# A change to a kernel

A Trainium2 kernel in raw Bass. Each change is traced through the code before it is run; then its result is given, and at the end why.

## The inputs

From the reference program:

~~~python
kernel_name = 'mk_gnn_preln_d1_gnn_r32_8821ce'
_drawn_inputs = setup_inputs
def setup_inputs(seed: int=0):
    np.random.seed(seed)
    _w = jnp.asarray
    def _rec_inputs():
        import jax
        import jax.numpy as jnp
        _gk = jax.random.key(seed)
        x = -0.000202 + 1 * jax.random.normal(jax.random.fold_in(_gk, 1), (50000, 128), jnp.float32)
        src = jax.random.randint(jax.random.fold_in(_gk, 2), (25000,), 0, 50000, jnp.int32)
        dst = jnp.minimum((50000 * jax.random.uniform(jax.random.fold_in(_gk, 3), (25000,)) ** 2.0).astype(jnp.int32), 49999)
        _o = jnp.argsort(dst, stable=True)
        src = src[_o]
        dst = dst[_o]
        edge_attr_32 = 0.000196303 + 1.00016 * jax.random.normal(jax.random.fold_in(_gk, 11), (25000, 32), jnp.float32)
        return (x, src, dst, edge_attr_32)
    x, src, dst, edge_attr_32 = _rec_inputs()
    def _L0_gnn_setup():
        import jax, jax.numpy as jnp
        import numpy as np
        N = 50000
        E = 25000
        NODE_DIM = 128
        EDGE_DIM = 32
        HIDDEN = 128
        def _linear_params(key, fan_in, fan_out):
            kw, kb = jax.random.split(key)
            bound = 1.0 / np.sqrt(fan_in)
            W = jax.random.uniform(kw, (fan_in, fan_out), minval=-bound, maxval=bound, dtype=jnp.float32)
            b = jax.random.uniform(kb, (fan_out,), minval=-bound, maxval=bound, dtype=jnp.float32)
            return (W, b)
        key = jax.random.key(seed)
        ks = jax.random.split(key, 7)
        h = jax.random.normal(ks[0], (N, NODE_DIM), dtype=jnp.float32)
        edge_index = jax.random.randint(ks[1], (2, E), 0, N, dtype=jnp.int64)
        edge_attr = jax.random.normal(ks[2], (E, EDGE_DIM), dtype=jnp.float32)
        Wm1, bm1 = _linear_params(ks[3], 2 * NODE_DIM + EDGE_DIM, HIDDEN)
        Wm2, bm2 = _linear_params(ks[4], HIDDEN, HIDDEN)
        Wu1, bu1 = _linear_params(ks[5], NODE_DIM + HIDDEN, HIDDEN)
        Wu2, bu2 = _linear_params(ks[6], HIDDEN, NODE_DIM)
        return {'h': h, 'edge_attr': edge_attr, 'Wm1': Wm1, 'bm1': bm1, 'Wm2': Wm2, 'bm2': bm2, 'Wu1': Wu1, 'bu1': bu1, 'Wu2': Wu2, 'bu2': bu2, 'edge_index': edge_index}
    _L0_gnn_all = _L0_gnn_setup()
    _L0_gnn_in = {k: v for k, v in _L0_gnn_all.items() if k in ('Wm1', 'bm1', 'Wm2', 'bm2', 'Wu1', 'bu1', 'Wu2', 'bu2')}
    del _L0_gnn_all
    return {'x': x, 'src': src, 'dst': dst, 'edge_attr_32': edge_attr_32, 'L0_gnn_Wm1': _L0_gnn_in['Wm1'], 'L0_gnn_bm1': _L0_gnn_in['bm1'], 'L0_gnn_Wm2': _L0_gnn_in['Wm2'], 'L0_gnn_bm2': _L0_gnn_in['bm2'], 'L0_gnn_Wu1': _L0_gnn_in['Wu1'], 'L0_gnn_bu1': _L0_gnn_in['bu1'], 'L0_gnn_Wu2': _L0_gnn_in['Wu2'], 'L0_gnn_bu2': _L0_gnn_in['bu2']}
def setup_inputs(seed=0):
    import zlib
    import numpy as np
    out = dict(_drawn_inputs(seed))
    spreads = {}
    factors = {'edge_attr_32': 8.0,
     'L0_gnn_Wm1': 6.792,
     'L0_gnn_bm1': 25.389,
     'L0_gnn_Wm2': 4.96,
     'L0_gnn_bm2': 33.164,
     'L0_gnn_bu1': 6.228,
     'L0_gnn_bu2': 4.107}
    for name, (base, spread) in spreads.items():
        noise = np.random.default_rng([zlib.crc32(name.encode()), seed]).standard_normal(out[name].shape)
        drawn = base * np.exp(spread * noise) if base else spread * noise
        out[name] = jnp.asarray(drawn.astype(out[name].dtype))
    for name, factor in factors.items():
        out[name] = (out[name] * factor).astype(out[name].dtype)
    return out
~~~

## The kernel

This version passes the check below. Parts that the changes do not touch are left out, as marked.

~~~python
from contextlib import ExitStack
import numpy as np
import concourse.bass as bass
from concourse import mybir
F32 = mybir.dt.float32
F32R = mybir.dt.float32r
I32 = mybir.dt.int32
ALU = mybir.AluOpType
ACT = mybir.ActivationFunctionType
AX_X = mybir.AxisListType.X
P = 128
N, E, D, DE = 50000, 25000, 128, 32
W = 4 * P
STEPS = -(-E // W)
ET = 4 * STEPS
SPARE = 3
GROUPS = -(-N // W)
LAST = N - W
NEW = (GROUPS - 1) * W
EPS = 1e-5
STAT = 12
TABLE = 18
assert GROUPS == 2 * STEPS and (NEW - LAST) % 4 == 0
def run_steps(eng, total, first, last, unroll, body):
    first, last = -(-first // unroll) * unroll, last // unroll * unroll
    for s in range(first):
        body(s, s % unroll, s // unroll)
    with eng.Fori(first // unroll, last // unroll) as use:
        for slot in range(unroll):
            body(use * unroll + slot, slot, use)
    for s in range(last, total):
        body(s, s % unroll, s // unroll)
def at_least(s, k):
    return not isinstance(s, int) or s >= k
def below(s, k):
    return not isinstance(s, int) or s < k
def build(nc, x, ends, dst_rows, dst_cols, edge_t, wm1, bm1, wm2, bm2, wu1, bu1, wu2, bu2, out):
    with ExitStack() as ctx:
        def sb(name, shape, dt=F32, on=ctx):
            return on.enter_context(nc.sbuf_tensor(name, shape, dt))
        def ps(name, shape, dt=F32):
            return ctx.enter_context(nc.psum_tensor(name, shape, dt))
        def sem(name):
            return ctx.enter_context(nc.semaphore(name))
        ht_d = nc.dram_tensor("ht_scratch", (GROUPS, P, W), F32).ap()
        xh_d = nc.dram_tensor("xh_scratch", (GROUPS, P, W), F32).ap()
        ext_d = nc.dram_tensor("extremes_scratch", (2, ET), F32).ap()
        rng_d = nc.dram_tensor("ranges_scratch", (GROUPS, 2), I32).ap()
        w_src, w_dst, w_msg = sb("w_src", [P, D]), sb("w_dst", [P, D]), sb("w_msg", [P, D])
        w_edge = sb("w_edge", [DE, D])
        w_uh, w_ua, w_out = sb("w_uh", [P, D]), sb("w_ua", [P, D]), sb("w_out", [P, D])
        b_m1, b_m2, b_u1 = sb("b_m1", [P, 1]), sb("b_m2", [P, 1]), sb("b_u1", [P, 1])
        b_out = sb("b_out", [P, W])
# ... lines 54 to 58 left out
        ht_i, xh_i = sb("ht_i", [P, 4, W]), sb("xh_i", [P, 4, W])
        banks = [ps(f"bank{i}", [P, W]) for i in range(8)]
# ... lines 61 to 70 left out
        s_sd = sem("sd_ready")
        s_zv = sem("z_by_vector")
        s_za = sem("z_by_scalar")
        s_xh = sem("xh_ready")
        s_tr = sem("transposed")
        s_ht = sem("ht_ready")
        s_m1, s_m2, s_msg = sem("m1_summed"), sem("m2_summed"), sem("msg_summed")
        s_m1t, s_m2t, s_msgs = sem("m1t_ready"), sem("m2t_ready"), sem("msgs_ready")
        s_sto = [sem(f"scratch_stored{i}") for i in range(2)]
        s_ldh = [sem(f"ht_loaded{i}") for i in range(4)]
        s_ldx = [sem(f"xh_loaded{i}") for i in range(4)]
        s_hot, s_hot_x = sem("onehots_ready"), sem("more_onehots_ready")
        s_hi, s_hi_x = sem("high_parts_ready"), sem("more_high_parts_ready")
        s_lo, s_lo_x = sem("low_parts_ready"), sem("more_low_parts_ready")
        s_used = [sem(f"further_tiles_used{i}") for i in range(2)]
        s_agg = sem("u_summed")
        s_ut = sem("u_ready")
        s_xb = sem("xh_biased")
        s_o = sem("out_summed")
        s_fin = sem("out_ready")
        s_out = [sem(f"out_stored{i}") for i in range(4)]
        def load_group(sp, g, slot):
            sp.dma_start(ht_i[:, slot, :], ht_d[g]).then_inc(s_ldh[slot], 16)
            sp.dma_start(xh_i[:, slot, :], xh_d[g]).then_inc(s_ldx[slot], 16)
        with ExitStack() as one:
            ident = sb("ident", [P, P], on=one)
            ends_all = sb("ends_all", [P, STEPS, 8], I32, on=one)
            ends_now = sb("ends_now", [P, 4, 8], I32, on=one)
            dst_i = sb("dst_i", [P, ET + SPARE], I32, on=one)
            minus_i = sb("minus_i", [P, GROUPS], I32, on=one)
# ... lines 101 to 115 left out
            ht = sb("ht", [P, 2, 4, W], on=one)
# ... lines 117 to 121 left out
            spare = zn[:, 1, :, :].rearrange("p t d -> p (t d)")[0:GROUPS]
            reaches, hit = spare[:, 0:ET], spare[:, ET:2 * ET]
            ahead, behind = spare[:, 2 * ET:3 * ET], spare[:, 3 * ET:4 * ET]
            rows_f = xh_o[0:ET // 2, 0, 0, 0:2 * P].rearrange("q (k e) -> q k e", k=2)
            node_i = xh_o[:, 0, 1, :].bitcast(I32)
            up_i, down_i = xh_o[:, 1, 0, 0:ET].bitcast(I32), xh_o[:, 1, 0, ET:2 * ET].bitcast(I32)
            p_tr, (p_m1, p_m2, p_msg) = banks[0:4], banks[4:7]
            def sync_1(sp):
                sp.dma_start(ends_all[:], ends).then_inc(s_idx, 16)
                sp.dma_start(rows_i[:], dst_rows).then_inc(s_ext, 16)
                def load_nodes(s, slot):
                    if below(s, STEPS - 1):
                        sp.dma_start(xn[:, slot].rearrange("p (h j) d -> p h (j d)", h=2),
                                     x[bass.ds(s * 2 * W, 2 * W), :].rearrange("(h p j) d -> p h (j d)", h=2, p=P)
                                     ).then_inc(s_xn[slot], 16)
                    else:
                        for h, row in enumerate((s * 2 * W, LAST)):
                            sp.dma_start(xn[:, slot, 4 * h:4 * h + 4],
                                         x[row:row + W, :].rearrange("(p j) d -> p j d", p=P)).then_inc(s_xn[slot], 16)
                    sp.dma_start(edge[:, slot], edge_t[:, bass.ds(s * W, W)]).then_inc(s_xn[slot], 16)
                load_nodes(0, 0)
                sp.dma_start(dst_i[:], dst_cols).then_inc(s_ext, 16)
                sp.dma_start(b_m1[:], bm1).then_inc(s_w, 16)
                sp.dma_start(b_m2[:], bm2).then_inc(s_w, 16)
                sp.dma_start(b_u1[:], bu1).then_inc(s_w, 16)
                sp.wait_ge(s_pre, 3)
                for a in range(2):
                    sp.dma_start(ext_d[a].rearrange("(q k) -> q k", k=2), ext[:, a, :]).then_inc(s_ext, 16)
                load_nodes(1, 1)
                sp.wait_ge(s_ext, 64)
                for a in range(2):
                    sp.dma_start(ext_all[:, a, :], ext_d[a].partition_broadcast(P)).then_inc(s_ext, 16)
                for to, of in ((w_src, wm1[0:D]), (w_dst, wm1[D:2 * D]), (w_edge, wm1[2 * D:2 * D + DE]), (w_msg, wm2),
                               (w_ua, wu1[D:2 * D])):
                    sp.dma_start(to[:], of).then_inc(s_w, 16)
                load_nodes(2, 2)
                load_nodes(3, 3)
                for to, of in ((w_uh, wu1[0:D]), (w_out, wu2), (b_out, bu2)):
                    sp.dma_start(to[:], of).then_inc(s_w, 16)
                sp.wait_ge(s_pre, TABLE)
                sp.dma_start(rng_d, rng_i[:]).then_inc(s_rng, 16)
                sp.wait_ge(s_rng, 16)
                sp.dma_start(ranges[:], rng_d.rearrange("(o g) c -> o (g c)", o=1)).then_inc(s_rng, 16)
                def body(s, slot, use):
                    if below(s, STEPS) and at_least(s, 4):
                        sp.wait_ge(s_xh, 2 * (s - 3))
                        sp.wait_ge(s_m1, s - 3)
                        load_nodes(s, slot)
                    if at_least(s, 3):
                        to, half = bass.ds(2 * (s - 3), 2), (slot + 1) % 2
                        sp.wait_ge(s_ht, 4 * (s - 2))
                        sp.dma_start(ht_d[to].rearrange("g p f -> p g f"), ht[:, half, 2:4]).then_inc(s_sto[half], 16)
                        sp.wait_ge(s_xh, 2 * (s - 2))
                        sp.dma_start(xh_d[to].rearrange("g p f -> p g f"), xh_o[:, half]).then_inc(s_sto[half], 16)
                run_steps(sp, STEPS + 3, 4, STEPS - 1, 4, body)
                for g in range(4):
                    load_group(sp, g, g)
                sp.wait_ge(s_rng, 32)
                for half in range(2):
                    sp.wait_ge(s_sto[half], 32 * ((STEPS + 1 - half) // 2))
            def gpsimd_1(pool):
                pool.iota(base_i[:], [[0, 1]], base=0, channel_multiplier=W).then_inc(s_cst, 1)
                pool.iota(up_i, [[1, ET]], base=1, channel_multiplier=0).then_inc(s_cst, 1)
                pool.iota(down_i, [[-1, ET]], base=ET, channel_multiplier=0).then_inc(s_cst, 1)
                pool.iota(node_i, [[1, 4], [4, P]], base=0, channel_multiplier=0).then_inc(s_cst, 1)
                pool.iota(minus_i[:], [[-W, GROUPS]], base=0, channel_multiplier=0).then_inc(s_cst, 1)
                pool.memset(ident[:], 0.0).then_inc(s_cst, 1)
                pool.memset(msgs[:, ET:, :], 0.0).then_inc(s_cst, 1)
                pool.wait_ge(s_idx, 16)
                pool.tensor_copy(ends_now[:, 0], ends_all[:, 0, :]).then_inc(s_cp, 1)
                def body(s, slot, use):
                    pool.wait_ge(s_cp, s + 1)
                    if at_least(s, 4):
                        pool.wait_ge(s_tr, 4 * (s - 3) - 2)
                    if below(s, STEPS - 1):
                        if at_least(s, 3):
                            pool.wait_ge(s_xg[(slot + 1) % 4], 128 * use + (128 if slot == 3 else 0))
                        pool.tensor_copy(ends_now[:, (slot + 1) % 4], ends_all[:, s + 1, :]).then_inc(s_cp, 1)
                    for t in range(8):
                        pool.indirect_dma_start(
                            xg[:, slot, t, :], None, x,
                            bass.IndirectOffsetOnAxis(ap=ends_now[:, slot, t:t + 1], axis=0)).then_inc(s_xg[slot], 16)
                    if not at_least(s, 1):
                        pool.wait_ge(s_cst, 6)
                        pool.affine_select(out=ident[:], in_=ident[:], compare_op=ALU.not_equal, fill=1.0, base=0,
                                           pattern=[[-1, P]], channel_multiplier=1).then_inc(s_cst, 1)
# ... lines 208 to 235 left out
            VECTOR_TILES = 9
            def vector_1(dve):
                steps = [0]
                def did(ins, wait=True):
                    steps[0] += 1
                    ins.then_inc(s_pre, 1)
                    if wait:
                        dve.wait_ge(s_pre, steps[0])
                start_table(dve, did)
                def stat_of_nodes(s, slot, t):
                    dve.bn_stats(bn[:, slot % 2, 8 + t, :], xn[:, slot, t, :])
                def stat_of_ends(s, slot, use):
                    dve.wait_ge(s_xg[slot], 128 * use + 128)
                    for t in range(8):
                        ins = dve.bn_stats(bn[:, slot % 2, t, :], xg[:, slot, t, :])
                    ins.then_inc(s_stat, 1)
                def statistics(s, slot, between):
                    half = slot % 2
# ... lines 254 to 261 left out
                    dve.scalar_tensor_tensor(out=sq[:], in0=diff[:], scalar=0.25, in1=diff[:], op0=ALU.mult,
                                             op1=ALU.mult).then_inc(s_stat, 1)
                    dve.tensor_scalar(mean[:, half], pair[:, :, 0], 0.5, None, ALU.mult).then_inc(s_stat, 1)
                    between(1)
                    dve.wait_ge(s_stat, STAT * s + 5)
                    dve.scalar_tensor_tensor(out=var[:], in0=pair[:, :, 1], scalar=1.0 / D, in1=sq[:], op0=ALU.mult,
                                             op1=ALU.add).then_inc(s_stat, 1)
                    between(2)
                    dve.wait_ge(s_stat, STAT * s + 6)
                    dve.tensor_scalar(veps[:], var[:], EPS, None, ALU.add).then_inc(s_stat, 1)
                    for i in range(3, 6):
                        between(i)
# ... lines 274 to 290 left out
                def x_plus_h(s, slot, h):
                    half = slot % 2
                    dve.scalar_tensor_tensor(
                        out=xh_o[:, half, h, :].rearrange("p (j d) -> p j d", j=4), in0=zn[:, half, 4 * h:4 * h + 4, :],
                        scalar=0.0, in1=xn[:, slot, 4 * h:4 * h + 4, :], op0=ALU.max, op1=ALU.add).then_inc(s_xh, 1)
                def normalise(s, slot):
                    if at_least(s, 2):
                        dve.wait_ge(s_tr, 4 * (s - 1))
                        dve.wait_ge(s_xh, 2 * (s - 1))
                    for t in range(VECTOR_TILES):
                        if t < 8:
                            of = to = xg[:, slot, t, :]
                        else:
                            of, to = xn[:, slot, t - 8, :], zn[:, slot % 2, t - 8, :]
                        ins = dve.tensor_scalar(to, of, mean[:, slot % 2, t:t + 1], rstd[:, slot % 2, t:t + 1],
                                                ALU.subtract, ALU.mult)
                        if t in (3, 7, VECTOR_TILES - 1):
                            ins.then_inc(s_zv, 1)
                def body(s, slot, use):
                    prev, prev2 = (slot - 1) % 4, (slot - 2) % 4
                    if below(s, STEPS):
                        dve.wait_ge(s_xn[slot], 32 * use + 32 + (0 if below(s, STEPS - 1) else 16))
                    def between(i):
                        if i < 8 and below(s, STEPS):
                            stat_of_nodes(s, slot, i)
                        if i == 8 and at_least(s, 2):
                            dve.wait_ge(s_za, 2 * (s - 1))
                            dve.wait_ge(s_zv, 3 * (s - 1))
                            if at_least(s, 4):
                                dve.wait_ge(s_sto[slot % 2], 64 * use + (32 if slot >= 2 else 0) - 32)
                        if i >= 8 and at_least(s, 2):
                            x_plus_h(s - 2, prev2, i - 8)
                    if at_least(s, 1) and below(s, STEPS + 1):
                        statistics(s - 1, prev, between)
                        normalise(s - 1, prev)
                    else:
                        for i in range(10):
                            between(i)
                    if not at_least(s, 1):
                        finish_table(dve, did)
                        assert steps[0] == TABLE
                    if below(s, STEPS):
                        stat_of_ends(s, slot, use)
                run_steps(dve, STEPS + 2, 4, STEPS - 1, 4, body)
            def scalar_1(act):
                act.wait_ge(s_w, 16 * 11)
                def body(s, slot, use):
                    has_norm, has_msg = at_least(s, 1) and below(s, STEPS + 1), at_least(s, 2)
                    prev = (slot - 1) % 4
                    def normalise(tiles):
                        for t in tiles:
                            ins = act.activation(zn[:, prev % 2, t - 8, :], xn[:, prev, t - 8, :], ACT.Identity,
                                                 bias=shift[:, prev % 2, t:t + 1], scale=rstd[:, prev % 2, t:t + 1])
                        ins.then_inc(s_za, 1)
                    def relu(qs):
                        for q in qs:
                            act.wait_ge(s_tr, 4 * (s - 1) + q + 1)
                            act.activation(ht[:, prev % 2, q, :], p_tr[q][:], ACT.Relu).then_inc(s_ht, 1)
                    if has_norm:
                        act.wait_ge(s_stat, STAT * (s - 1) + 7)
                        act.activation(sd[:], veps[:], ACT.Sqrt).then_inc(s_sd, 1)
                    if has_msg:
                        act.wait_ge(s_m1, s - 1)
                        act.activation(m1t[:], p_m1[:], ACT.Relu, bias=b_m1[:]).then_inc(s_m1t, 1)
                    if has_norm:
                        act.wait_ge(s_stat, STAT * (s - 1) + 12)
                        normalise(range(VECTOR_TILES, 12))
                    if has_msg:
                        act.wait_ge(s_m2, s - 1)
                        act.activation(m2t[:], p_m2[:], ACT.Relu, bias=b_m2[:]).then_inc(s_m2t, 1)
                    if has_norm:
                        normalise(range(12, 16))
                    if has_norm:
                        if at_least(s, 3):
                            act.wait_ge(s_sto[prev % 2], 64 * use + (-32, 0, 0, 32)[slot])
                        relu(range(2))
                    if has_msg:
                        act.wait_ge(s_msg, s - 1)
                        act.activation(msgs[:, bass.ds(4 * (s - 2), 4), :], p_msg[:].rearrange("p (j d) -> p j d", j=4),
                                       ACT.Copy).then_inc(s_msgs, 1)
                    if has_norm:
                        relu(range(2, 4))
                run_steps(act, STEPS + 2, 4, STEPS - 1, 4, body)
            def tensor_1(pe):
                pe.wait_ge(s_w, 16 * 11)
                pe.wait_ge(s_cst, 8)
                def transposes(s, slot, qs):
                    for q in qs:
                        pe.wait_ge(s_zv, 3 * s + min(q, 2) + 1)
                        if q >= 2:
                            pe.wait_ge(s_za, 2 * s + q - 1)
                        if at_least(s, 1):
                            pe.wait_ge(s_ht, 4 * (s - 1) + q + 1)
                        for j in range(4):
                            of = xg[:, slot, 4 * q + j, :] if q < 2 else zn[:, slot % 2, 4 * (q - 2) + j, :]
                            ins = pe.transpose(p_tr[q][:, j * P:(j + 1) * P], of, ident[:])
                        ins.then_inc(s_tr, 1)
                def messages(s, slot, use, part):
                    if part == 0:
                        pe.wait_ge(s_ht, 4 * s + 2)
                        pe.wait_ge(s_xn[slot], 32 * use + 32 + (0 if below(s, STEPS - 1) else 16))
                        if at_least(s, 1):
                            pe.wait_ge(s_m1t, s)
                        pe.matmul(p_m1[:], w_src[:], ht[:, slot % 2, 0, :], start=True, stop=False)
                        pe.matmul(p_m1[:], w_dst[:], ht[:, slot % 2, 1, :], start=False, stop=False)
                        pe.matmul(p_m1[:], w_edge[:], edge[:, slot, :], start=False, stop=True).then_inc(s_m1, 1)
                    if part == 1:
                        pe.wait_ge(s_m1t, s + 1)
                        pe.matmul(p_m2[:], w_msg[:], m1t[:], start=True, stop=True).then_inc(s_m2, 1)
                    if part == 2:
                        pe.wait_ge(s_m2t, s + 1)
                        if at_least(s, 1):
                            pe.wait_ge(s_msgs, s)
                        for j in range(4):
                            ins = pe.matmul(p_msg[:, j * D:(j + 1) * D], m2t[:, j * P:(j + 1) * P], w_ua[:],
                                            start=True, stop=True)
                        ins.then_inc(s_msg, 1)
                def body(s, slot, use):
                    prev, prev2 = (slot - 1) % 4, (slot - 2) % 4
                    for part, qs in enumerate(((), (0, 1), (2, 3))):
                        if at_least(s, 2):
                            messages(s - 2, prev2, use - (slot < 2), part)
                        if at_least(s, 1) and below(s, STEPS + 1):
                            transposes(s - 1, prev, qs)
                run_steps(pe, STEPS + 2, 4, STEPS - 1, 4, body)
# ... lines 416 to 418 left out
                block.vector(vector_1)
                block.scalar(scalar_1)
                block.tensor(tensor_1)
        with ExitStack() as two:
            hot = sb("hot", [P, 10, W], F32R, on=two)
            high, low = sb("high", [P, 10, D], F32R, on=two), sb("low", [P, 10, D], F32R, on=two)
            u_t = sb("u_t", [P, 2, W], on=two)
            out_o = sb("out_o", [P, 4, W], on=two)
            p_agg, p_out = banks[0:2], banks[2:4]
            def sync_2(sp):
                def store(g, slot):
                    sp.wait_ge(s_fin, g + 1)
                    if below(g, GROUPS - 1):
                        rows, of = out[bass.ds(g * W, W), :], out_o[:, slot, :]
                    else:
                        rows, of = out[NEW:N, :], out_o[(NEW - LAST) // 4:P, slot, :]
                    sp.dma_start(rows.rearrange("(p j) d -> p (j d)", j=4), of).then_inc(s_out[slot], 16)
                def body(g, slot, use):
                    if below(g, GROUPS) and at_least(g, 4):
                        sp.wait_ge(s_fin, g - 3)
                        load_group(sp, g, slot)
                    if at_least(g, 4):
                        store(g - 4, slot)
                run_steps(sp, GROUPS + 4, 4, GROUPS, 4, body)
                for slot in range(4):
                    sp.wait_ge(s_out[slot], 16 * len(range(slot, GROUPS, 4)))
            class EdgeTiles:
                def __init__(self, eng, name):
                    self.eng = eng
                    self.regs = [eng.alloc_register(f"{name}_range{i}") for i in range(2)]
                    self.count = eng.alloc_register(f"{name}_count")
                    eng.reg_mov(self.count, 0)
                    self.in_pair = [eng.alloc_register(f"{name}_in_pair{i}") for i in range(2)]
                    for count in self.in_pair:
                        eng.reg_mov(count, 1)
                def up_to(self):
                    self.eng.reg_add(self.count, self.count, 1)
                    return self.eng.snap(self.count, min_val=1, max_val=GROUPS * ET)
                def wait_for_slot(self, pair):
                    count = self.in_pair[pair]
                    self.eng.wait_ge(s_used[pair], self.eng.snap(count, min_val=1, max_val=GROUPS * ET))
                    self.eng.reg_add(count, count, 1)
                def visit(self, g, par, regular, more):
                    eng = self.eng
                    eng.load(self.regs, ranges[0:1, bass.ds(g * 2, 2)])
                    lo = eng.snap(self.regs[0], min_val=0, max_val=ET - 2)
                    hi = eng.snap(self.regs[1], min_val=2, max_val=ET)
                    regular(lo, 2 * par, 0)
                    with eng.If(hi > lo + 2):
                        more(lo + 2, 4 + par, None)
                    with eng.If(hi > lo + 3):
                        with eng.Fori(lo + 3, hi, 4) as k:
                            more(k, 6, 0)
                            more(k + 1, 7, 0)
                            with eng.If(hi > k + 2):
                                more(k + 2, 8, 1)
                                more(k + 3, 9, 1)
                    regular(lo + 1, 2 * par + 1, 1)
            def gpsimd_2(pool):
                tiles = EdgeTiles(pool, "pool")
                def body(g, slot, use):
                    def part(k, at):
                        return pool.tensor_tensor(low[:, at, :], msgs[:, k, :], high[:, at, :].bitcast(F32), ALU.subtract)
                    def regular(k, at, n):
                        pool.wait_ge(s_hi, 2 * g + n + 1)
                        part(k, at).then_inc(s_lo, 1)
                    def more(k, at, pair):
                        pool.wait_ge(s_hi_x, tiles.up_to())
                        part(k, at).then_inc(s_lo_x, 1)
                    tiles.visit(g, slot % 2, regular, more)
                    pool.wait_ge(s_ldx[slot], 16 * use + 16)
                    pool.tensor_tensor(xh_i[:, slot, :], xh_i[:, slot, :], b_out[:], ALU.add).then_inc(s_xb, 1)
                run_steps(pool, GROUPS, 4, GROUPS, 4, body)
            def vector_2(dve):
                tiles = EdgeTiles(dve, "dve")
                def onehots(g, slot):
                    def onehot(k, at):
                        return dve.tensor_scalar(hot[:, at, :], node[:], dst_f[:, bass.ds(k, 1)],
                                                 minus_base[:, bass.ds(g, 1)], ALU.subtract, ALU.is_equal)
                    def regular(k, at, n):
                        onehot(k, at).then_inc(s_hot, 1)
                    def more(k, at, pair):
                        if pair is not None:
                            tiles.wait_for_slot(pair)
                        tiles.up_to()
                        onehot(k, at).then_inc(s_hot_x, 1)
                    if at_least(g, 2):
                        dve.wait_ge(s_agg, g - 1)
                    tiles.visit(g, slot % 2, regular, more)
                def finish(g, slot, use):
                    dve.wait_ge(s_o, g + 1)
                    dve.wait_ge(s_xb, g + 1)
                    if at_least(g, 4):
                        dve.wait_ge(s_out[slot], 16 * use)
                    dve.tensor_tensor(out_o[:, slot, :], p_out[slot % 2][:], xh_i[:, slot, :], ALU.add
                                      ).then_inc(s_fin, 1)
                def body(g, slot, use):
                    if below(g, GROUPS):
                        onehots(g, slot)
                    if at_least(g, 2):
                        finish(g - 2, (slot - 2) % 4, use - (slot < 2))
                run_steps(dve, GROUPS + 2, 6, GROUPS, 4, body)
            def scalar_2(act):
                tiles = EdgeTiles(act, "act")
                def high_parts(g, slot):
                    def part(k, at):
                        return act.activation(high[:, at, :], msgs[:, k, :], ACT.Copy)
                    def regular(k, at, n):
                        part(k, at).then_inc(s_hi, 1)
                    def more(k, at, pair):
                        if pair is not None:
                            tiles.wait_for_slot(pair)
                        tiles.up_to()
                        part(k, at).then_inc(s_hi_x, 1)
                    if at_least(g, 2):
                        act.wait_ge(s_agg, g - 1)
                    tiles.visit(g, slot % 2, regular, more)
                def body(g, slot, use):
                    if below(g, GROUPS):
                        high_parts(g, slot)
                    if at_least(g, 1):
                        act.wait_ge(s_agg, g)
                        if at_least(g, 3):
                            act.wait_ge(s_o, g - 2)
                        prev = (slot - 1) % 2
                        act.activation(u_t[:, prev, :], p_agg[prev][:], ACT.Relu, bias=b_u1[:]).then_inc(s_ut, 1)
                run_steps(act, GROUPS + 1, 4, GROUPS, 2, body)
            def tensor_2(pe):
                tiles = EdgeTiles(pe, "pe")
                for pair in range(2):
                    pe.matmul(p_out[0][:, 0:D], w_out[:], w_out[:], start=True, stop=True).then_inc(s_used[pair], 2)
                def sums(g, slot, use):
                    to = p_agg[slot % 2][:]
                    def add(at, stop):
                        pe.matmul(to, low[:, at, :], hot[:, at, :], start=False, stop=False, skip_group_check=True)
                        return pe.matmul(to, high[:, at, :], hot[:, at, :], start=False, stop=stop,
                                         skip_group_check=True)
                    def regular(k, at, n):
                        pe.wait_ge(s_hot, 2 * g + n + 1)
                        pe.wait_ge(s_lo, 2 * g + n + 1)
                        ins = add(at, n == 1)
                        if n == 1:
                            ins.then_inc(s_agg, 1)
                    def more(k, at, pair):
                        count = tiles.up_to()
                        pe.wait_ge(s_hot_x, count)
                        pe.wait_ge(s_lo_x, count)
                        ins = add(at, False)
                        if pair is not None:
                            ins.then_inc(s_used[pair], 1)
                    pe.wait_ge(s_ldh[slot], 16 * use + 16)
                    if at_least(g, 2):
                        pe.wait_ge(s_ut, g - 1)
                    pe.matmul(to, w_uh[:], ht_i[:, slot, :], start=True, stop=False, skip_group_check=True)
                    tiles.visit(g, slot % 2, regular, more)
                def body(g, slot, use):
                    if at_least(g, 2):
                        half = slot % 2
                        pe.wait_ge(s_ut, g - 1)
                        if at_least(g, 4):
                            pe.wait_ge(s_fin, g - 3)
                        for j in range(4):
                            ins = pe.matmul(p_out[half][:, j * D:(j + 1) * D], u_t[:, half, j * P:(j + 1) * P],
                                            w_out[:], start=True, stop=True)
                        ins.then_inc(s_o, 1)
                    if below(g, GROUPS):
                        sums(g, slot, use)
                run_steps(pe, GROUPS + 2, 4, GROUPS, 4, body)
            with nc.Block() as block:
                block.sync(sync_2)
                block.gpsimd(gpsimd_2)
                block.vector(vector_2)
                block.scalar(scalar_2)
                block.tensor(tensor_2)
def kernel(**inputs):
# ... lines 594 to 598 left out
    both = np.stack([np.pad(a, (0, pad)).reshape(STEPS, 4, P) for a in (src, dst)], 1)
# ... lines 600 to 603 left out
    def get(name):
        return np.asarray(inputs["L0_gnn_" + name])
# ... lines 606 to 613 left out
    args = [nc.dram_tensor(k, v.shape, mybir.dt.from_np(v.dtype), kind="ExternalInput").ap() for k, v in arrays.items()]
    out = nc.dram_tensor("out", (N, D), F32, kind="ExternalOutput").ap()
# ... lines 616 to 618 left out
~~~

## The check

Each version is built for the chip and then run in the instruction-level simulator with its race detector on. The run must end, and the outputs must be finite and agree with the reference within bounds. A version can fail by a data race, a semaphore race, a deadlock, NaN or inf, wrong values, a read of memory that it has not written, or a refusal by the build. The simulator fills memory that was never written with NaN and refuses most reads of bytes that still belong to an earlier tile.

## Change 1, to the kernel above

~~~diff
--- before.py
+++ after.py
@@ -74,6 +74,7 @@
         s_xh = sem("xh_ready")
         s_tr = sem("transposed")
         s_ht = sem("ht_ready")
+        s_hus, s_hu = sem("wh_summed"), sem("wh_ready")
         s_m1, s_m2, s_msg = sem("m1_summed"), sem("m2_summed"), sem("msg_summed")
         s_m1t, s_m2t, s_msgs = sem("m1t_ready"), sem("m2t_ready"), sem("msgs_ready")
         s_sto = [sem(f"scratch_stored{i}") for i in range(2)]
@@ -84,13 +85,16 @@
         s_lo, s_lo_x = sem("low_parts_ready"), sem("more_low_parts_ready")
         s_used = [sem(f"further_tiles_used{i}") for i in range(2)]
         s_agg = sem("u_summed")
+        s_sum, s_pre_u = sem("edge_sums_copied"), sem("pre_u_ready")
         s_ut = sem("u_ready")
         s_xb = sem("xh_biased")
+        s_sel, s_bias, s_bias_lo = sem("row_sel_steps"), sem("bias_rows_made"), sem("bias_low_made")
         s_o = sem("out_summed")
         s_fin = sem("out_ready")
         s_out = [sem(f"out_stored{i}") for i in range(4)]
-        def load_group(sp, g, slot):
+        def load_h(sp, g, slot):
             sp.dma_start(ht_i[:, slot, :], ht_d[g]).then_inc(s_ldh[slot], 16)
+        def load_xh(sp, g, slot):
             sp.dma_start(xh_i[:, slot, :], xh_d[g]).then_inc(s_ldx[slot], 16)
         with ExitStack() as one:
             ident = sb("ident", [P, P], on=one)
@@ -125,7 +129,7 @@
             rows_f = xh_o[0:ET // 2, 0, 0, 0:2 * P].rearrange("q (k e) -> q k e", k=2)
             node_i = xh_o[:, 0, 1, :].bitcast(I32)
             up_i, down_i = xh_o[:, 1, 0, 0:ET].bitcast(I32), xh_o[:, 1, 0, ET:2 * ET].bitcast(I32)
-            p_tr, (p_m1, p_m2, p_msg) = banks[0:4], banks[4:7]
+            p_tr, (p_m1, p_m2, p_msg, p_hu) = banks[0:4], banks[4:8]
             def sync_1(sp):
                 sp.dma_start(ends_all[:], ends).then_inc(s_idx, 16)
                 sp.dma_start(rows_i[:], dst_rows).then_inc(s_ext, 16)
@@ -170,12 +174,14 @@
                     if at_least(s, 3):
                         to, half = bass.ds(2 * (s - 3), 2), (slot + 1) % 2
                         sp.wait_ge(s_ht, 4 * (s - 2))
+                        sp.wait_ge(s_hu, s - 2)
                         sp.dma_start(ht_d[to].rearrange("g p f -> p g f"), ht[:, half, 2:4]).then_inc(s_sto[half], 16)
                         sp.wait_ge(s_xh, 2 * (s - 2))
                         sp.dma_start(xh_d[to].rearrange("g p f -> p g f"), xh_o[:, half]).then_inc(s_sto[half], 16)
                 run_steps(sp, STEPS + 3, 4, STEPS - 1, 4, body)
                 for g in range(4):
-                    load_group(sp, g, g)
+                    load_h(sp, g, g)
+                    load_xh(sp, g, g)
                 sp.wait_ge(s_rng, 32)
                 for half in range(2):
                     sp.wait_ge(s_sto[half], 32 * ((STEPS + 1 - half) // 2))
@@ -335,7 +341,8 @@
             def scalar_1(act):
                 act.wait_ge(s_w, 16 * 11)
                 def body(s, slot, use):
-                    has_norm, has_msg = at_least(s, 1) and below(s, STEPS + 1), at_least(s, 2)
+                    has_norm = at_least(s, 1) and below(s, STEPS + 1)
+                    has_msg = at_least(s, 2) and below(s, STEPS + 2)
                     prev = (slot - 1) % 4
                     def normalise(tiles):
                         for t in tiles:
@@ -349,6 +356,9 @@
                     if has_norm:
                         act.wait_ge(s_stat, STAT * (s - 1) + 7)
                         act.activation(sd[:], veps[:], ACT.Sqrt).then_inc(s_sd, 1)
+                    if at_least(s, 3):
+                        act.wait_ge(s_hus, s - 2)
+                        act.activation(ht[:, (slot - 3) % 2, 2, :], p_hu[:], ACT.Copy).then_inc(s_hu, 1)
                     if has_msg:
                         act.wait_ge(s_m1, s - 1)
                         act.activation(m1t[:], p_m1[:], ACT.Relu, bias=b_m1[:]).then_inc(s_m1t, 1)
@@ -361,16 +371,16 @@
                     if has_norm:
                         normalise(range(12, 16))
                     if has_norm:
-                        if at_least(s, 3):
-                            act.wait_ge(s_sto[prev % 2], 64 * use + (-32, 0, 0, 32)[slot])
                         relu(range(2))
                     if has_msg:
                         act.wait_ge(s_msg, s - 1)
                         act.activation(msgs[:, bass.ds(4 * (s - 2), 4), :], p_msg[:].rearrange("p (j d) -> p j d", j=4),
                                        ACT.Copy).then_inc(s_msgs, 1)
                     if has_norm:
+                        if at_least(s, 3):
+                            act.wait_ge(s_sto[prev % 2], 64 * use + (-32, 0, 0, 32)[slot])
                         relu(range(2, 4))
-                run_steps(act, STEPS + 2, 4, STEPS - 1, 4, body)
+                run_steps(act, STEPS + 3, 4, STEPS - 1, 4, body)
             def tensor_1(pe):
                 pe.wait_ge(s_w, 16 * 11)
                 pe.wait_ge(s_cst, 8)
@@ -394,6 +404,10 @@
                         pe.matmul(p_m1[:], w_src[:], ht[:, slot % 2, 0, :], start=True, stop=False)
                         pe.matmul(p_m1[:], w_dst[:], ht[:, slot % 2, 1, :], start=False, stop=False)
                         pe.matmul(p_m1[:], w_edge[:], edge[:, slot, :], start=False, stop=True).then_inc(s_m1, 1)
+                        pe.wait_ge(s_ht, 4 * s + 3)
+                        if at_least(s, 1):
+                            pe.wait_ge(s_hu, s)
+                        pe.matmul(p_hu[:], w_uh[:], ht[:, slot % 2, 2, :], start=True, stop=True).then_inc(s_hus, 1)
                     if part == 1:
                         pe.wait_ge(s_m1t, s + 1)
                         pe.matmul(p_m2[:], w_msg[:], m1t[:], start=True, stop=True).then_inc(s_m2, 1)
@@ -422,7 +436,10 @@
         with ExitStack() as two:
             hot = sb("hot", [P, 10, W], F32R, on=two)
             high, low = sb("high", [P, 10, D], F32R, on=two), sb("low", [P, 10, D], F32R, on=two)
+            pre_u = sb("pre_u", [P, W], on=two)
             u_t = sb("u_t", [P, 2, W], on=two)
+            bias_rows, row_sel = sb("bias_rows", [P, W], F32R, on=two), sb("row_sel", [P, P], F32R, on=two)
+            row_sel_f = sb("row_sel_f", [P, P], on=two)
             out_o = sb("out_o", [P, 4, W], on=two)
             p_agg, p_out = banks[0:2], banks[2:4]
             def sync_2(sp):
@@ -434,9 +451,15 @@
                         rows, of = out[NEW:N, :], out_o[(NEW - LAST) // 4:P, slot, :]
                     sp.dma_start(rows.rearrange("(p j) d -> p (j d)", j=4), of).then_inc(s_out[slot], 16)
                 def body(g, slot, use):
+                    if at_least(g, 3) and below(g, GROUPS - 1):
+                        if slot % 2 == 1:
+                            sp.wait_ge(s_pre_u, 2 * use + slot // 2)
+                        else:
+                            sp.wait_ge(s_agg, g - 2)
+                        load_h(sp, g + 1, (slot + 1) % 4)
                     if below(g, GROUPS) and at_least(g, 4):
                         sp.wait_ge(s_fin, g - 3)
-                        load_group(sp, g, slot)
+                        load_xh(sp, g, slot)
                     if at_least(g, 4):
                         store(g - 4, slot)
                 run_steps(sp, GROUPS + 4, 4, GROUPS, 4, body)
@@ -476,7 +499,14 @@
                     regular(lo + 1, 2 * par + 1, 1)
             def gpsimd_2(pool):
                 tiles = EdgeTiles(pool, "pool")
-                def body(g, slot, use):
+                pool.memset(row_sel_f[:], 0.0).then_inc(s_sel, 1)
+                pool.wait_ge(s_sel, 1)
+                pool.memset(row_sel_f[0:1], 1.0).then_inc(s_sel, 1)
+                pool.memset(row_sel_f[P // 2:P // 2 + 1], 1.0).then_inc(s_sel, 1)
+                pool.wait_ge(s_bias, 1)
+                pool.tensor_tensor(bias_rows[P // 2:P], b_out[P // 2:P], bias_rows[P // 2:P].bitcast(F32), ALU.subtract
+                                   ).then_inc(s_bias_lo, 1)
+                def low_parts(g, slot):
                     def part(k, at):
                         return pool.tensor_tensor(low[:, at, :], msgs[:, k, :], high[:, at, :].bitcast(F32), ALU.subtract)
                     def regular(k, at, n):
@@ -486,9 +516,18 @@
                         pool.wait_ge(s_hi_x, tiles.up_to())
                         part(k, at).then_inc(s_lo_x, 1)
                     tiles.visit(g, slot % 2, regular, more)
-                    pool.wait_ge(s_ldx[slot], 16 * use + 16)
-                    pool.tensor_tensor(xh_i[:, slot, :], xh_i[:, slot, :], b_out[:], ALU.add).then_inc(s_xb, 1)
-                run_steps(pool, GROUPS, 4, GROUPS, 4, body)
+                def body(g, slot, use):
+                    if below(g, GROUPS):
+                        low_parts(g, slot)
+                    prev = (slot - 1) % 4
+                    if slot % 2 == 1:
+                        pool.wait_ge(s_sum, 2 * use + slot // 2 + 1)
+                        pool.wait_ge(s_ldh[prev], 16 * use + 16)
+                        pool.tensor_tensor(pre_u[:], pre_u[:], ht_i[:, prev, :], ALU.add).then_inc(s_pre_u, 1)
+                    elif at_least(g, 2):
+                        pool.wait_ge(s_ldx[prev], 16 * (use - (slot < 1)) + 16)
+                        pool.tensor_tensor(xh_i[:, prev, :], xh_i[:, prev, :], b_out[:], ALU.add).then_inc(s_xb, 1)
+                run_steps(pool, GROUPS + 1, 4, GROUPS, 4, body)
             def vector_2(dve):
                 tiles = EdgeTiles(dve, "dve")
                 def onehots(g, slot):
@@ -505,9 +544,12 @@
                     if at_least(g, 2):
                         dve.wait_ge(s_agg, g - 1)
                     tiles.visit(g, slot % 2, regular, more)
-                def finish(g, slot, use):
+                def finish(g, slot, use, odd_before):
                     dve.wait_ge(s_o, g + 1)
-                    dve.wait_ge(s_xb, g + 1)
+                    if slot % 2 == 1:
+                        dve.wait_ge(s_xb, odd_before + 1)
+                    else:
+                        dve.wait_ge(s_ldx[slot], 16 * use + 16)
                     if at_least(g, 4):
                         dve.wait_ge(s_out[slot], 16 * use)
                     dve.tensor_tensor(out_o[:, slot, :], p_out[slot % 2][:], xh_i[:, slot, :], ALU.add
@@ -515,9 +557,9 @@
                 def body(g, slot, use):
                     if below(g, GROUPS):
                         onehots(g, slot)
-                    if at_least(g, 2):
-                        finish(g - 2, (slot - 2) % 4, use - (slot < 2))
-                run_steps(dve, GROUPS + 2, 6, GROUPS, 4, body)
+                    if at_least(g, 3):
+                        finish(g - 3, (slot - 3) % 4, use - (slot < 3), 2 * use + slot // 2 - 2)
+                run_steps(dve, GROUPS + 3, 8, GROUPS, 4, body)
             def scalar_2(act):
                 tiles = EdgeTiles(act, "act")
                 def high_parts(g, slot):
@@ -533,15 +575,26 @@
                     if at_least(g, 2):
                         act.wait_ge(s_agg, g - 1)
                     tiles.visit(g, slot % 2, regular, more)
+                act.activation(bias_rows[:], b_out[:], ACT.Copy).then_inc(s_bias, 1)
+                act.wait_ge(s_sel, 3)
+                act.activation(row_sel[:], row_sel_f[:], ACT.Copy).then_inc(s_bias, 1)
+                def u_of(g, half, of):
+                    if at_least(g, 2):
+                        act.wait_ge(s_o, g - 1)
+                    act.activation(u_t[:, half, :], of, ACT.Relu, bias=b_u1[:]).then_inc(s_ut, 1)
                 def body(g, slot, use):
                     if below(g, GROUPS):
                         high_parts(g, slot)
-                    if at_least(g, 1):
+                    if slot == 1:
                         act.wait_ge(s_agg, g)
                         if at_least(g, 3):
-                            act.wait_ge(s_o, g - 2)
-                        prev = (slot - 1) % 2
-                        act.activation(u_t[:, prev, :], p_agg[prev][:], ACT.Relu, bias=b_u1[:]).then_inc(s_ut, 1)
+                            act.wait_ge(s_ut, g - 2)
+                        act.activation(pre_u[:], p_agg[0][:], ACT.Copy).then_inc(s_sum, 1)
+                    elif at_least(g, 2):
+                        act.wait_ge(s_pre_u, use)
+                        u_of(g - 2, 0, pre_u[:])
+                        act.wait_ge(s_agg, g)
+                        u_of(g - 1, 1, p_agg[1][:])
                 run_steps(act, GROUPS + 1, 4, GROUPS, 2, body)
             def tensor_2(pe):
                 tiles = EdgeTiles(pe, "pe")
@@ -549,14 +602,15 @@
                     pe.matmul(p_out[0][:, 0:D], w_out[:], w_out[:], start=True, stop=True).then_inc(s_used[pair], 2)
                 def sums(g, slot, use):
                     to = p_agg[slot % 2][:]
-                    def add(at, stop):
-                        pe.matmul(to, low[:, at, :], hot[:, at, :], start=False, stop=False, skip_group_check=True)
+                    even = slot % 2 == 0
+                    def add(at, stop, start=False):
+                        pe.matmul(to, low[:, at, :], hot[:, at, :], start=start, stop=False, skip_group_check=True)
                         return pe.matmul(to, high[:, at, :], hot[:, at, :], start=False, stop=stop,
                                          skip_group_check=True)
                     def regular(k, at, n):
                         pe.wait_ge(s_hot, 2 * g + n + 1)
                         pe.wait_ge(s_lo, 2 * g + n + 1)
-                        ins = add(at, n == 1)
+                        ins = add(at, n == 1, n == 0 and even)
                         if n == 1:
                             ins.then_inc(s_agg, 1)
                     def more(k, at, pair):
@@ -566,24 +620,36 @@
                         ins = add(at, False)
                         if pair is not None:
                             ins.then_inc(s_used[pair], 1)
-                    pe.wait_ge(s_ldh[slot], 16 * use + 16)
+                    if even:
+                        if at_least(g, 2):
+                            pe.wait_ge(s_sum, 2 * use + slot // 2)
+                    else:
+                        pe.wait_ge(s_ldh[slot], 16 * use + 16)
+                        if at_least(g, 2):
+                            pe.wait_ge(s_ut, g - 1)
+                        pe.matmul(to, w_uh[:], ht_i[:, slot, :], start=True, stop=False, skip_group_check=True)
+                    tiles.visit(g, slot % 2, regular, more)
+                def outs(g, half):
+                    pe.wait_ge(s_ut, g + 1)
                     if at_least(g, 2):
-                        pe.wait_ge(s_ut, g - 1)
-                    pe.matmul(to, w_uh[:], ht_i[:, slot, :], start=True, stop=False, skip_group_check=True)
-                    tiles.visit(g, slot % 2, regular, more)
+                        pe.wait_ge(s_fin, g - 1)
+                    even = half == 0
+                    if even:
+                        if not at_least(g, 1):
+                            pe.wait_ge(s_bias, 2)
+                            pe.wait_ge(s_bias_lo, 1)
+                        pe.matmul(p_out[half][:], row_sel[:], bias_rows[:], start=True, stop=False,
+                                  skip_group_check=True)
+                    for j in range(4):
+                        ins = pe.matmul(p_out[half][:, j * D:(j + 1) * D], u_t[:, half, j * P:(j + 1) * P],
+                                        w_out[:], start=not even, stop=True, skip_group_check=True)
+                    ins.then_inc(s_o, 1)
                 def body(g, slot, use):
-                    if at_least(g, 2):
-                        half = slot % 2
-                        pe.wait_ge(s_ut, g - 1)
-                        if at_least(g, 4):
-                            pe.wait_ge(s_fin, g - 3)
-                        for j in range(4):
-                            ins = pe.matmul(p_out[half][:, j * D:(j + 1) * D], u_t[:, half, j * P:(j + 1) * P],
-                                            w_out[:], start=True, stop=True)
-                        ins.then_inc(s_o, 1)
+                    if at_least(g, 3):
+                        outs(g - 3, (slot - 3) % 2)
                     if below(g, GROUPS):
                         sums(g, slot, use)
-                run_steps(pe, GROUPS + 2, 4, GROUPS, 4, body)
+                run_steps(pe, GROUPS + 3, 4, GROUPS, 4, body)
             with nc.Block() as block:
                 block.sync(sync_2)
                 block.gpsimd(gpsimd_2)
~~~

### Trace

1. Hunks in order.
- New semaphores `s_hus`, `s_hu`, `s_sum`, `s_pre_u`, `s_sel`, `s_bias`, `s_bias_lo`; `load_group` splits into `load_h` and `load_xh`.
- `p_hu` is `banks[7]`.
- `sync_1`: the `ht` store also waits on `s_hu`.
- `scalar_1`: copies `p_hu` into `ht[:, (slot - 3) % 2, 2, :]`; the `s_sto` wait moves behind `relu(range(2))`; 52 trips.
- `tensor_1`: a `w_uh` matmul into `p_hu`.
- Phase two adds `pre_u`, `bias_rows`, `row_sel`, `row_sel_f`.
- `sync_2`: `load_h` runs one group ahead.
- `gpsimd_2`: builds selector and low bias, adds `ht_i` to `pre_u` (even groups), `b_out` to `xh_i` (odd groups).
- `vector_2`: `finish` lags three groups.
- `scalar_2`: even groups pass through `pre_u`.
- `tensor_2`: even sums start on an edge tile; even outputs start on a bias matmul.
STEPS = 49, GROUPS = 98.

2. `p_hu` and `ht[.., 2]` for step k. PE waits `s_ht, 4 * s + 3`, the Relu of q = 2, and `s_hu, s`, the copy of step k-1 out of bank 7. ScalarE trip s waits `s_hus, s - 2`, the matmul of step s-3, then overwrites that matmul's own input. Trip 3 writes half 0 for step 0, trip 4 half 1, trip 51 half 0 for step 48 at `s_hus` 49, the last value PE gives. Sync trip 51 waits `s_hu` 49. `w_uh` is among the 3 + 5 + 3 = 11 loads behind `s_w, 16 * 11`. q = 2 holds group 2k, so only even groups hold W·h in `ht_d`.

3. Does the moved `s_sto` wait expose `ht[.., 0:2]`? The store reads `ht[:, half, 2:4]` only. The previous reader of q = 0, 1 in that half is the `p_m1` group of step s-3, and `act.wait_ge(s_m1, s - 1)` earlier in the trip covers it. `relu(range(2, 4))` still waits: trip 3 for `s_sto[0]` 32 (step 0), trip 4 for `s_sto[1]` 32 (step 1). That store itself waited for the copy through `s_hu`.

4. A cycle in phase one? PE trip s needs the copy in ScalarE trip s, which follows the Sqrt and so `s_stat` from VectorE trip s. ScalarE trip s-1 ends on the store of step s-4 (needs its own earlier copy and `s_xh` from VectorE trip s-2) and on transposes in PE trip s-1 (needs `s_hu` s-3, same earlier copy). The printed waits of VectorE trip s are on the load of step s, `s_za` from ScalarE trip s-1 and the store of step s-4. All point backwards. Parts of `statistics` and `start_table` are left out.

5. `ht_i` slots. Sync trip g refills the slot of group g-3. For g = 3 it waits `s_pre_u` 0 + 1 = 1 (group 0 added), g = 5 waits 2 (group 2), g = 95 waits 47 (group 92). For g = 4 it waits `s_agg` 2, which follows the `w_uh` matmul of group 1; the Trainium skill, "PSUM — Partial Sum Buffer", states that matmuls complete in program order. g = 96 loads group 97, the last. Pool trip 1 waits `s_ldh[0]` 16, trip 97 waits `s_ldh[0]` 400, the 25th load. Each refill is issued only after the consumer passed the previous count, so one DMA is in flight per semaphore.

6. `pre_u` and `p_agg`. First writer of `pre_u` is the copy in ScalarE trip 1, after `s_agg` 1. Pool trip 1 waits `s_sum` 1, trip 97 waits 49. ScalarE unrolls by 2, so `s_pre_u, use` is 1 at trip 2 and 49 at trip 98. The next copy waits `s_ut, g - 2`: at g = 3 the value 1, the Relu that read group 0. PE restarts `p_agg[0]` after `s_sum` 1 at g = 2 and 2 at g = 4; `p_agg[1]` after `s_ut, g - 1`, the Relu of group g-2. `u_of` waits `s_o, g - 1` before reusing a half of `u_t`.

7. `xh_i`. Pool trip 2 waits `s_ldx[1]` 16, trip 4 `s_ldx[3]` 16, trip 98 biases group 97 as increment 49. VectorE trip 4 finishes group 1 with `odd_before` 0 and waits `s_xb` 1; trip 6 waits 2; trip 100 has 50 + 0 - 2 = 48 and waits 49. Even groups wait on `s_ldx` directly: trip 7, group 4, value 32. The loop starts at 8, so g-3 ≥ 5 whenever `at_least(g, 4)` is taken as true.

8. Does the crowded-group path hang? `onehots(g)`, `high_parts(g)` and `low_parts(g)` need PE inside `sums(g)`. Before it, `outs(g - 3)` needs `s_ut` g-2 (ScalarE trip g-2 or g-1) and `s_fin` g-4 (VectorE trip g-2). `sums(g)` needs `s_sum` or `s_ut` from ScalarE trip g-1, and for odd g the load of sync trip g-1, which follows `s_fin` g-5 and `s_agg` g-3. ScalarE's even trip G needs pool trip G-1, `s_o` G-2 from the head of PE trip G, and `s_agg` G. `finish(g - 3)` needs sync trip g-3 and pool trip g-2. No engine waits on a later trip of one that waits on it.

9. Bias operands. `row_sel_f` is wholly zeroed, pool waits `s_sel` 1, then sets partitions 0 and 64; ScalarE waits 3. Pool's `s_bias` 1 is the `bias_rows` copy, since ScalarE's queue is strict FIFO. ScalarE's first copy has no wait, so the setup cannot lock. Pool touches SBUF only, with all three operands on partitions 64 to 127. PE waits `s_bias` 2 and `s_bias_lo` 1 at group 0. The product is row 0 (rounded) plus row 64 (remainder) on every output partition. This equals the bias if the rows of `b_out` are equal; the host layout is left out, though each partition holds four nodes of the same 128 features.

10. Written-bits. For even outputs the bias matmul has `start=True` over 128 × 512 fp32, one bank, and the four matmuls add with `start=False`. For odd outputs each block starts and none accumulates. Even sums start in `regular(lo, .., 0)`, which `visit` always runs first and which covers the whole bank. `p_out` reuse is closed by `s_fin, g - 1`. Even groups get W·h from step 2 and the bias from PE; odd groups get W·h from PE and the bias from pool: each term once.

11. Space grows by 5 KiB per partition in phase two; the total cannot be formed from the printed lines. Seven semaphores are small against the 256 on the core, of which some are reserved.

12. No fault was found in counts, ordering, first writes or values. The riskiest new access is the ScalarE overwrite of `ht[.., 2]` between PE's read and the store, closed by `act.wait_ge(s_hus, s - 2)` and `sp.wait_ge(s_hu, s - 2)`. What remains open is a build limit not visible in the printed lines. The version is expected to pass.

Verdict before the run: it passes the check (chance of passing: 82 in 100).

### Result

The version failed with a data race.

~~~text
RaceCondition: Serialization hazard (Pool instruction with Q7 core 0 reading SBUF partitions 64-79 then Pool instruction with Q7 core 4 reading SBUF partitions 64-79): the earlier instruction is Pool instruction #458 and engine Pool is only synchronized with Pool instructions through #457 when the current instruction issues; two Q7 cores both reading, or both writing, the same 16 SBUF partitions at the same time can corrupt data and hang the Pool engine (seen on trn2 hardware). Make the Pool engine wait for the earlier instruction's completion before it issues the current one.
Earlier instruction:
I-2260 :  PL TensorTensor wait:S[bias_rows_made]>=1 out=[dt.float32r@bias_rows_set+32768:[[512, 64], [1, 512]]] in=[dt.float32@b_out_set+32768:[[512, 64], [1, 512]], dt.float32@bias_rows_set+32768:[[512, 64], [1, 512]]] op=AluOpType.subtract  update:S[bias_low_made]++1
Current instruction:
I-2267 :  PL TensorTensor out=[dt.float32r@low_set:[[1280, 128], [1, 128]]] in=[dt.float32@msgs_set:R[Pool_tmp_2272][[25472, 128], [1, 128]], dt.float32@high_set:[[1280, 128], [1, 128]]] op=AluOpType.subtract  update:S[low_parts_ready]++1
~~~

## Trying a fix

The message names two Pool reads of partitions 64-79. Earlier instruction #458 is the added subtract over `bias_rows[P // 2:P]`. Its operands start at partition 64, and Q7 cores are counted from there, so core 0 serves 64-79. The current instruction is the first subtract into `low`. It starts at partition 0, so core 4 serves 64-79. Between them Pool waits only on `s_hi`; ScalarE's wait for `s_sel` 3 explains synchronization through #457, the last memset, but nothing covers `s_bias_lo`. PE's wait on that semaphore does not hold Pool. The added half-range subtract set the fault off. Pool must itself wait for `s_bias_lo` 1 before any full-range instruction. The full memset already has its wait, and the memset at partition 64 and the subtract both use core 0 there.

~~~diff
--- before.py
+++ after.py
@@ -507,4 +507,5 @@
                 pool.tensor_tensor(bias_rows[P // 2:P], b_out[P // 2:P], bias_rows[P // 2:P].bitcast(F32), ALU.subtract
                                    ).then_inc(s_bias_lo, 1)
+                pool.wait_ge(s_bias_lo, 1)
                 def low_parts(g, slot):
                     def part(k, at):
~~~

Pool now issues its first `low` subtract only after the bias subtract has completed, so cores 0 and 4 cannot overlap on partitions 64-79. The wait counts the only increment of `s_bias_lo`. That instruction needs only ScalarE's first copy, which has no preceding wait, so no cycle forms. No space or later count changes. The remaining risk is a fault in the later group pipeline that this early stop hid; its counts recount consistently. Chance of passing: 90 in 100.

The patched version passed the check.

The run confirms that the wait for `s_bias_lo` 1 clears the reported pair, and the check found no further fault behind it; the patched version was not run on a chip. The patch cures the fault by making Pool wait for the subtraction's completion. It gives up only the overlap between that one setup instruction and Pool's first `visit`, and keeps the whole change. The printed code shows no other place to mend.

## Why change 1 failed

The deciding rule comes from the message: two Q7 cores must not both read, or both write, the same 16 partitions at once, even of different tensors. The Trainium skill, "GPSIMD Engine Reference", agrees that consecutive Pool instructions are no barrier between cores. Before change 1 every phase-two Pool compute instruction spanned all 128 partitions, so each partition kept one core.

On trn2, such an overlap has been seen to corrupt data and hang the engine, as the message says; whether the cores meet depends on timing.

The trace in hindsight. Step 9 visited the line and closed it on operand legality: "Pool touches SBUF only, with all three operands on partitions 64 to 127." It then followed `s_bias_lo` only to its PE consumer and did not look at the next instruction on Pool. The skill's warning that Pool cores run on into the next instruction was grounds for suspicion. Step 12's "No fault was found" and its choice of riskiest access fall with this. Step 4's list of VectorE waits omits `s_tr`, `s_xh`, `s_zv`, `s_xg` and VectorE's own `s_stat`, without effect on the result. The semaphore counts in steps 2 to 8 recount correctly, and the patched version passed with them unchanged.

To carry over. When a change adds a GpSimd compute instruction whose operands start at another partition than those of its neighbours on Pool, check the instructions before it and after it. Where two of them put different Q7 cores on the same 16 partitions, both reading or both writing, Pool must be held until the earlier one has completed before it issues the later one, even when the two share no tensor. Two instructions that give those partitions to the same core need no wait for this reason. A wait by the consumer on another engine does not supply this order unless Pool in turn waits for what that engine did after its wait.
